# A change to a kernel

A Trainium2 kernel in raw Bass. Each change is traced through the code before it is run; then its result is given, and at the end why.

## The inputs

From the reference program:

~~~python
kernel_name = 'mk_recurrent_d4_jaxref_r8_c3e849'
~~~

The reference program's inputs, by name, type and shape:

~~~text
L0_attn_hidden_states: float32 [16, 256, 128]
L0_attn_alpha: float32 [1, 1, 128]
L0_attn_fc_w: float32 [128, 128]
L0_attn_fc_b: float32 [128]
L0_attn_fc_r_w: float32 [128, 128]
L0_attn_fc_r_b: float32 [128]
L0_attn_fc_i_w: float32 [128, 128]
L0_attn_fc_i_b: float32 [128]
L0_attn_fc_gate_w: float32 [128, 128]
L0_attn_fc_gate_b: float32 [128]
L0_attn_norm_w: float32 [128]
L0_attn_norm2_w: float32 [128]
L0_attn_mlp_gate_w: float32 [384, 128]
L0_attn_mlp_gate_b: float32 [384]
L0_attn_mlp_fc_w: float32 [384, 128]
L0_attn_mlp_fc_b: float32 [384]
L0_attn_out_w: float32 [128, 384]
L0_attn_out_b: float32 [128]
L0_ffn_wqkv: float32 [2, 128, 1536]
L0_ffn_q_scale: float32 [2, 64]
L0_ffn_k_scale: float32 [2, 64]
L0_ffn_wo: float32 [2, 512, 128]
L0_ffn_ln_g: float32 [2, 128]
L0_ffn_ln_b: float32 [2, 128]
L0_ffn_w1: float32 [2, 128, 682]
L0_ffn_b1: float32 [2, 682]
L0_ffn_w2: float32 [2, 341, 128]
L0_ffn_b2: float32 [2, 128]
L1_attn_w_attn: float32 [384, 128]
L1_attn_w_proj: float32 [128, 128]
L1_ffn_Wg: float32 [128, 8]
L1_ffn_bg: float32 [8]
L1_ffn_W1: float32 [8, 128, 512]
L1_ffn_b1: float32 [8, 512]
L1_ffn_W2: float32 [8, 512, 128]
L1_ffn_b2: float32 [8, 128]
L2_attn_Wqa: float32 [128, 64]
L2_attn_Wqb: float32 [64, 128]
L2_attn_Wkva: float32 [128, 32]
L2_attn_Wkvb: float32 [32, 64]
L2_attn_Wout: float32 [128, 128]
L2_attn_bout: float32 [128]
L2_ffn_W1: float32 [512, 128]
L2_ffn_b1: float32 [512]
L2_ffn_W2: float32 [128, 512]
L2_ffn_b2: float32 [128]
L3_attn_W_kv: float32 [128, 32]
L3_attn_g_kv: float32 [32]
L3_attn_W_kdec: float32 [32, 128]
L3_attn_W_vdec: float32 [32, 128]
L3_attn_W_q: float32 [128, 64]
L3_attn_W_qdec: float32 [64, 128]
L3_attn_W_krope: float32 [128, 512]
L3_attn_W_qrope: float32 [64, 512]
L3_attn_W_o: float32 [128, 128]
L3_ffn_w_freq_real: float32 [128, 128]
L3_ffn_w_freq_imag: float32 [128, 128]
L3_ffn_bias: float32 [128]
~~~

## The kernel

This version passes the check below. Parts that the changes do not touch are left out, as marked.

~~~python
from contextlib import ExitStack
import numpy as np
import concourse.bass as bass
from concourse import mybir
ALU = mybir.AluOpType
ACT = mybir.ActivationFunctionType
AX = mybir.AxisListType
F32 = mybir.dt.float32
BF16 = mybir.dt.bfloat16
I32, U32 = mybir.dt.int32, mybir.dt.uint32
P = 128
B, L = 16, 256
# ... lines 13 to 16 left out
H16, D8 = 16, 8
GW = 64
KEY_LAG, VALUE_LAG = 4, 6
# ... lines 20 to 25 left out
NEXP, EH = 8, 512
BIG = -1e30
CREDIT = 3
def const_cast():
# ... lines 30 to 40 left out
    parts = [("ident", ident), ("causal_q", causal), ("causal_k", causal.T), ("local_q0", local_q0),
# ... lines 42 to 49 left out
def const_local_rope():
    half = np.arange(0, D64, 2, dtype=np.float32)
# ... lines 52 to 60 left out
def const_rope8():
# ... lines 62 to 64 left out
    cos, sin = np.cos(fr)[:, d // 2].T, np.sin(fr)[:, d // 2].T
    return [("cos", cos), ("sin", np.where(d % 2 == 0, -1.0, 1.0)[:, None] * sin)]
def const_rope32():
    inv = np.float32(1.0) / np.float32(10000.0) ** (np.arange(0, 32, 2, dtype=np.float32) / np.float32(32))
    fr = np.outer(np.arange(L, dtype=np.float32), inv).astype(np.float32).astype(np.float64)
    cos, sin = [], []
# ... lines 71 to 91 left out
def widths(parts):
    at, where = 0, {}
# ... lines 94 to 97 left out
CAST = widths([(n, a.shape[1]) for n, a in const_cast()])
# ... lines 99 to 115 left out
def pack(tile, where):
    def part(name, lo=0, n=None, rows=P):
        at, width = where[name]
# ... lines 119 to 123 left out
def at_least(eng, sem, value):
    if isinstance(value, int) and value <= 0:
        return
    eng.wait_ge(sem, value)
# ... lines 128 to 134 left out
def layer_norm(k, call, src, dst, shift=False, affine=None, gate=None):
# ... lines 136 to 138 left out
    with ExitStack() as ctx:
# ... lines 140 to 144 left out
        if shift or gate is not None:
            @block.gpsimd
            def _(pool):
# ... lines 148 to 151 left out
                for t in range(NT):
                    if shift:
                        pool.wait_ge(s.ln_free, base + t + 1)
                        nc.gpsimd.tensor_copy(hs[0:64, t % U, :], src[0:64, cols(t)]).then_inc(s.ln_copied, 1)
# ... lines 156 to 177 left out
        def _(act):
            if gate is not None:
                for t in range(NT):
                    nc.scalar.activation(k.Y[:, cols(t)], k.Y[:, cols(t)], ACT.Silu).then_inc(s.silu, 1)
# ... lines 182 to 225 left out
def rms_norm(k, call, src, dst, weight, rows=P, mean="mean", before=None):
# ... lines 227 to 229 left out
    with ExitStack() as ctx:
# ... lines 231 to 264 left out
        def _(dve):
            nc.vector.tensor_scalar(wh[0:rows, :], weight, -0.5, None, ALU.mult).then_inc(s.rms_weight, 1)
            dve.wait_ge(s.rms_weight, call + 1)
# ... lines 268 to 360 left out
def recurrent_mixer(k, w, work):
    nc, s = k.nc, k.s
    XN, S, Y = k.XN, k.S, k.Y
# ... lines 364 to 367 left out
    sp = outer.enter_context(nc.sbuf_tensor("mix_sp", [P, 6], F32))
# ... lines 369 to 409 left out
    with outer as ctx:
# ... lines 411 to 433 left out
        def _(pool):
            for c in range(NC):
                cols = slice(c * 2 * TILE, (c + 1) * 2 * TILE)
                pool.wait_ge(s.decay, c + 1)
                nc.gpsimd.tensor_tensor(a2[:, c, :], R[:, cols], R[:, cols], ALU.mult).then_inc(s.decay2, 1)
            for t in range(NT):
                cols = slice(t * TILE, (t + 1) * TILE)
                pool.wait_ge(s.gated, t + 1)
                nc.gpsimd.tensor_tensor(Uv[:, cols], Uv[:, cols], XN[:, cols], ALU.add).then_inc(s.hs2, 1)
        @block.vector
        def _(dve):
            for c in range(NC):
                cols = slice(c * 2 * TILE, (c + 1) * 2 * TILE)
# ... lines 447 to 454 left out
            for t in range(NT):
                cols = slice(t * TILE, (t + 1) * TILE)
# ... lines 457 to 473 left out
def done(i, lag):
    return min(max(i - lag + 1, 0), B) if isinstance(i, int) else i - lag + 1
def live(i, lag):
    return not isinstance(i, int) or 0 <= i - lag < B
# ... lines 478 to 480 left out
LA_VALUE_LAG, LA_RING = 1, 2
LA_SCALED_FIRST = 2
LA_MAX_AT = 6
POOL_SCALED = [(1, 0, 0), (1, 1, 1), (1, 2, 0), (1, 3, 1), (0, 0, 0), (0, 1, 1)]
def local_attention(k, layer, w, rope, X0, Yd):
    nc, s, ps = k.nc, k.s, k.ps
    row0 = layer * B
    W65 = D64 + 1
    NS = 3
    NPOOL = len(POOL_SCALED)
    with ExitStack() as ctx:
        sb = lambda n, shape, dt=F32: ctx.enter_context(nc.sbuf_tensor(f"la{layer}_{n}", shape, dt))
# ... lines 493 to 501 left out
        ta = sb("ta", [P, 2, 2 * L])
        tb = sb("tb", [P, 2, 2 * L])
# ... lines 504 to 513 left out
        def scaled(n, g, j, e):
            part, chunk = placed(j, e)
            src = slice(32 * j, 32 * j + 32)
            to = QK[part:part + 32, n, g, :, :].rearrange("p (c a) t -> p c a t", a=2)[:, :, chunk, :]
            return to, rn[src, 2 * g:2 * g + 2, :], tc[src, g, :, e, :]
        @block.gpsimd
        def _(pool):
# ... lines 521 to 525 left out
            def step(i, n):
                b = row0 + i
                for x in range(H8):
                    if live(i, 0) and x == 0:
                        at_least(pool, s.la_vprod, 2 * (b - NS + 1) if live(i, NS) else 0)
                        nc.gpsimd.tensor_copy(hs[0:64, n, :], X0[0:64, bass.ds(i * L, L)]).then_inc(s.la_shifted, 1)
                        pool.wait_ge(s.la_shifted, 2 * b + 1)
                        nc.gpsimd.tensor_copy(hs[64:128, n, 1:L], X0[64:128, bass.ds(i * L, L - 1)]
# ... lines 534 to 542 left out
                    if live(i, 1) and x in (2, 3):
# ... lines 544 to 549 left out
                        for m in range(first, first + NPOOL // 2):
                            to, norm, src = scaled((n - 1) % NS, *POOL_SCALED[m])
                            nc.gpsimd.tensor_tensor(to, norm, src, ALU.mult).then_inc(s.la_qkp, 1)
                            pool.wait_ge(s.la_qkp, NPOOL * (b - 1) + m + 1)
                    if live(i, 0) and x in LA_PRODUCTS:
# ... lines 555 to 558 left out
                        nc.gpsimd.tensor_tensor(tc[:, p // 2, p % 2, :, :].rearrange("p e t -> p (e t)"), ta[:, p % 2, :],
                                                tb[:, p % 2, :], ALU.add).then_inc(s.la_rotated, 1)
            rows_pipeline(pool, step, 4, NS)
        @block.tensor
        def _(pe):
# ... lines 564 to 581 left out
            def head(n, h):
                part, chunk = placed(h % 4, 0)
                at = h // 4 * 2 + chunk
                return QK[part:part + 64, n, 0, at, :], QK[part:part + 64, n, 1, at, :]
# ... lines 586 to 631 left out
            def turn(i, half):
                b = row0 + i - 4
                pe.wait_ge(s.la_divided, 4 * b + 2 * (half + 1))
                bank6_read(i)
                at_least(pe, s.la_turned, 2 * b + half)
                pe.nop(nofuse=True)
                for c in range(2):
                    for q in range(2):
                        at = c * L + q * P
                        m = nc.tensor.transpose(ps[:, 6, at:at + P], ot[:, q, 2 * half + c, :], k.cf("identf"))
# ... lines 642 to 654 left out
            def step(i, n):
                for x in range(H8):
                    if live(i, 0) and x in LA_PRODUCTS:
                        product(i, n, LA_PRODUCTS[x])
                    row = 1 if x >= LA_MAX_AT else 2
                    if live(i, row):
                        maxima(i - row, (n - row) % NS, (x - LA_MAX_AT) % H8)
# ... lines 662 to 665 left out
                    row = 3 if x >= LA_VALUE_LAG else 4
                    if live(i, row):
                        values(i - row, (n - row) % NS, (x - LA_VALUE_LAG) % H8)
# ... lines 669 to 680 left out
        def _(act):
            act.wait_ge(s.la_init, 3 * (layer + 1))
            def step(i, n):
                b = row0 + i
                for x in range(H8):
# ... lines 686 to 696 left out
                    if live(i, 2) and x == 6:
# ... lines 698 to 700 left out
                        nc.scalar.copy(mT[:, (n - 2) % NS, :], ps[:, 6, 0:L]).then_inc(s.la_mt, 1)
# ... lines 702 to 708 left out
                    if live(i, 1) and x in (1, 2):
# ... lines 710 to 712 left out
                        nc.scalar.copy(V[:, (n - 1) % NS, x - 1, :, 0:D64], ps[:, 1 + x, :].rearrange("p (h d) -> p h d", d=D64)
                                       ).then_inc(s.la_vread, 1)
                    if live(i, 4) and x in (2, 3):
# ... lines 716 to 718 left out
                        nc.scalar.copy(oT[:, c:c + 2, :].rearrange("p c t -> p (c t)"), ps[:, 6, :]
# ... lines 720 to 722 left out
        def _(dve):
            for g, (c, si, one, two) in enumerate((("qc", "qs", "q1", "q2"), ("kc", "ks", "k1", "k2"))):
                nc.vector.tensor_scalar(tab[:, g, 0, :], rope(c), w(one), None, ALU.mult)
                nc.vector.tensor_scalar(tab[:, g, 1, :], rope(c), w(two), None, ALU.mult)
                nc.vector.tensor_scalar(tab[:, g, 2, :], rope(si), w(two), -1.0, ALU.mult, ALU.mult)
# ... lines 728 to 731 left out
            def rotate(i, p):
# ... lines 733 to 736 left out
                nc.vector.tensor_tensor(ta[:, p % 2, :], ps[:, p % 2, :], flat(tab[:, g, 0:2, :]), ALU.mult)
                nc.vector.tensor_tensor(tb[:, p % 2, 0:L], ps[:, p % 2, L:2 * L], tab[:, g, 2, :], ALU.mult)
                nc.vector.tensor_tensor(tb[:, p % 2, L:2 * L], ps[:, p % 2, 0:L], tab[:, g, 3, :], ALU.mult
# ... lines 740 to 751 left out
            def step(i, n):
                b = row0 + i
                for x in range(H8):
# ... lines 755 to 763 left out
                    if live(i, 4) and x == 5:
                        dve.wait_ge(s.la_out, b - 3)
                        nc.vector.tensor_tensor(Yd[:, bass.ds((i - 4) * L, L)], ps[:, 6, 0:L], X0[:, bass.ds((i - 4) * L, L)],
                                                ALU.add).then_inc(s.la_stored, 1)
                    row = 1 if x >= LA_MAX_AT else 2
                    h = (x - LA_MAX_AT) % H8
                    if live(i, row):
                        r = b - row
# ... lines 772 to 792 left out
                    if live(i, 1) and x in (2, 3):
                        half = own[:LA_SCALED_FIRST] if x == 2 else own[LA_SCALED_FIRST:]
# ... lines 795 to 799 left out
                        for g, j, e in half:
                            to, norm, src = scaled((n - 1) % NS, g, j, e)
                            m = nc.vector.tensor_tensor(to, norm, src, ALU.mult)
# ... lines 803 to 805 left out
def attention(k, call, slots, stack_dt, scale, rounds, value_from, value_w, out_w, out_b, make):
    nc, s, ps = k.nc, k.s, k.ps
    row0 = call * B
    rd0 = k.rounds
    sd0 = k.stack_dmas
    with ExitStack() as ctx:
        sb = lambda n, shape, dt=F32: ctx.enter_context(nc.sbuf_tensor(f"at{call}_{n}", shape, dt))
        a = Core()
        a.value_from = value_from
        a.row0, a.rd0, a.slots = row0, rd0, slots
        a.value_row = 1 if slots > 2 else 2
        xv = sb("xv", [a.value_from[0], slots, L])
        a.Qs = sb("qs", [P, slots, H16 * L], stack_dt)
        a.Ks = sb("ks", [P, slots, H16 * L], stack_dt)
        V = sb("v", [P, slots, 2, 2, 8 * GW + GW])
        nm = sb("nm", [P, 2, H16])
        nb = sb("nb", [P, 2, H16], BF16)
# ... lines 823 to 825 left out
        raw = sb("raw", [P, 2 * L])
        sums = sb("sums", [P, L])
        oT = sb("oT", [P, L])
        def heads(n, q, parity, half):
            lo = 4 * GW * parity + GW // 2 * half
# ... lines 831 to 833 left out
        hq = H16 // quarters
        nst = len(a.stack_loads(0, 0)) * quarters
        k.rounds += rounds * B
        k.stack_dmas += nst * B
# ... lines 838 to 843 stand in the diff
                def load(g):
                    r, nr = i - a.load_row, (n - a.load_row) % slots
                    b = row0 + r
                    if not live(i, a.load_row):
                        return
                    if g == 0:
                        sp.wait_ge(s.at_scratch, 32 * (b + 1))
                        sp.nop(nofuse=True)
                    at_least(sp, s.at_stacked, 16 * (sd0 + nst * r + nst // quarters * g))
                    sp.nop(nofuse=True)
                    if live(i, a.load_row + slots):
                        at_least(sp, s.at_keyed, H16 * (b - slots) + hq * (g + 1))
                        sp.nop(nofuse=True)
                    for dst, src in a.stack_loads(nr, g):
                        sp.dma_start(dst, src).then_inc(s.at_stacked, 16)
                for g in range(quarters // 2):
                    load(g)
                if live(i, 0):
# ... lines 862 to 866 left out
                    for dst, src in a.scratch_stores(n):
                        sp.dma_start(dst, src).then_inc(s.at_scratch, 16)
                for g in range(quarters // 2, quarters):
                    load(g)
# ... lines 871 to 876 stand in the diff
            for n in range(slots):
                for q in range(2):
                    for parity in range(2):
                        m = nc.gpsimd.memset(heads(n, q, parity, 1 - parity), 1.0)
            m.then_inc(s.at_init, 1)
            def step(i, n):
                b = row0 + i
                for x in range(H16):
                    if live(i, 0):
                        a.pool_round(pool, i, n, x)
                    if live(i, 4) and x == VALUE_LAG + 4:
                        pool.wait_ge(s.at_rec, b - 3)
                        at_least(pool, s.at_out, b - 4)
                        for g in range(4):
                            r = slice(32 * g, 32 * g + 32)
                            nc.gpsimd.tensor_tensor(oT[r, :], raw[r, g % 2 * L:(g % 2 + 1) * L], sums[r, :], ALU.mult
                                                    ).then_inc(s.at_divided, 1)
                            pool.wait_ge(s.at_divided, 4 * (b - 4) + g + 1)
                r = i + 1 - a.value_row
                if live(i, a.value_row - 1):
                    if live(i, a.value_row - 1 + slots):
                        at_least(pool, s.at_vprod, row0 + r - slots + 1)
                    nc.gpsimd.tensor_copy(xv[:, (n + 1 - a.value_row) % slots, :],
                                          value_from[1][0:value_from[0], bass.ds(r * L, L)]).then_inc(s.at_fetched, 1)
# ... lines 901 to 909 stand in the diff
                at_least(pe, s.at_vread, row0 + done(i - 1, a.value_row))
                at_least(pe, s.at_stored, row0 + done(i - 1, 4))
                pe.nop(nofuse=True)
                for q in range(2):
                    m = nc.tensor.transpose(ps[:, 1, q * P:(q + 1) * P], m2[:, q, :], k.cf("identf"))
                m.then_inc(s.at_shift, 1)
            def value_rows(i, n):
                pe.wait_ge(s.at_fetched, row0 + done(i, a.value_row))
# ... lines 918 to 923 left out
            def output(i):
                pe.wait_ge(s.at_divided, 4 * (row0 + i - 3))
                at_least(pe, s.at_vread, row0 + done(i, a.value_row))
# ... lines 927 to 929 left out
            def maxima(i, n, h):
                u = H16 * (row0 + i) + h
# ... lines 932 to 934 left out
                q, kk = a.Qs[:, n, h * L:(h + 1) * L], a.Ks[:, n, h * L:(h + 1) * L]
# ... lines 936 to 941 left out
            def keyed(i, n, h):
                u = H16 * (row0 + i) + h
# ... lines 944 to 946 left out
                q, kk = a.Qs[:, n, h * L:(h + 1) * L], a.Ks[:, n, h * L:(h + 1) * L]
# ... lines 948 to 950 left out
                nc.tensor.matmul(o[:, 0:128], k.cb("ident"), k.cb("causal_k"), start=False, stop=False)
                nc.tensor.matmul(o[:, 0:256], sel, mT[:, n, 0:256], start=False, stop=True)
                nc.tensor.matmul(o[:, 256:384], kk[:, 128:256], q[:, 128:256], start=True, stop=False)
                nc.tensor.matmul(o[:, 256:384], k.cb("ident"), k.cb("causal_k"), start=False, stop=False)
# ... lines 955 to 962 stand in the diff
                o = ps[row:row + GW, 7, g % 2 * L:(g % 2 + 1) * L]
                w = pr[:, h % RING, :]
                nc.tensor.matmul(o, V[:, n, 0, g // 2, lo:lo + GW], w[:, 0:L], start=(j == 0), stop=False)
                nc.tensor.matmul(o[:, P:L], V[:, n, 1, g // 2, lo:lo + GW], w[:, L:L + P], start=False, stop=(j == 3)
                                 ).then_inc(s.at_attended, 1)
            def step(i, n):
                for x in range(H16):
                    if live(i, 0) and x % ROUND == 0 and x // ROUND < rounds:
# ... lines 971 to 975 left out
                    for stage, lag in ((keyed, KEY_LAG), (values, VALUE_LAG)):
                        row = 3 + (x < lag)
                        if live(i, row):
                            stage(i - row, (n - row) % slots, (x - lag) % H16)
                    if live(i, a.value_row) and x == 7:
                        value_rows(i, (n - a.value_row) % slots)
                    if live(i, 4) and x == 14:
                        output(i)
# ... lines 984 to 997 stand in the diff
                        u = H16 * (b - row) + h
                        act.wait_ge(s.at_keyed, u + 1)
                        at_least(act, s.at_attended, u - RING + 1)
                        nc.scalar.activation(pr[:, h % RING, :], ps[:, 4 + h % 2, 0:384], ACT.Exp, scale=scale
                                             ).then_inc(s.at_prob, 1)
                    if live(i, 0):
                        a.act_round(act, i, n, x)
                    if live(i, 3) and x == 1:
                        act.wait_ge(s.at_shift, b - 2)
                        if live(i, 3 + slots):
# ... lines 1008 to 1019 stand in the diff
                        for q in range(2):
                            made = ps[:, 1, q * P:(q + 1) * P].rearrange("p (g r j d) -> p g r j d", r=2, j=4, d=D8)
                            for parity in range(2):
                                m = nc.scalar.copy(heads((n - a.value_row) % slots, q, parity, parity), made[:, :, parity])
                        m.then_inc(s.at_vread, 1)
# ... lines 1025 to 1034 stand in the diff
                    if live(i, 2):
                        dve.wait_ge(s.at_score, H16 * (b - 2) + x + 1)
                        if x == 0:
                            at_least(dve, s.at_m2, 3 * (b - 2))
                        nc.vector.tensor_reduce(nm[:, 0, x:x + 1], ps[:, 2 + x % 2, 0:128], AX.X, ALU.max, negate=True)
# ... lines 1040 to 1043 left out
                    if live(i, 4) and x == VALUE_LAG + 3:
                        dve.wait_ge(s.at_sums, b - 3)
                        nc.vector.reciprocal(sums[:], sums[:]).then_inc(s.at_rec, 1)
                    if live(i, 4) and x == 15:
                        dve.wait_ge(s.at_out, b - 3)
                        to = k.S[:, bass.ds((i - 4) * L, L)]
                        if out_b is None:
                            m = nc.vector.tensor_copy(to, ps[:, 1, 0:L])
# ... lines 1052 to 1057 stand in the diff
                    nc.vector.tensor_copy(nb[:], nm[:]).then_inc(s.at_m2, 1)
                    dve.wait_ge(s.at_m2, c + 1)
                    at_least(dve, s.at_shift, b - 2)
                    nc.vector.tensor_copy(m2[:, :, 0:H16], nb[:]).then_inc(s.at_m2, 1)
                    nc.vector.tensor_tensor(m2[:, :, 32:48], nm[:], nb[:], ALU.subtract).then_inc(s.at_m2, 1)
            rows_pipeline(dve, step, 4, slots)
def nothing(*_):
    pass
def split_stacks(k, a, sb, name):
    nc, s = k.nc, k.s
    a.parts = sb("parts", [P, 3, 2 * L], BF16)
# ... lines 1069 to 1071 left out
    def scratch_stores(n):
        return [(scr[n, j].rearrange("s p t -> p s t"), a.parts[:, :, j * L:(j + 1) * L]) for j in range(2)]
    def stack_loads(n, g):
        q, kk = (scr[n, j].rearrange("s (d h) t -> (s d) (h t)", h=H16) for j in range(2))
        return ([(a.Qs[0:24, n, :], q[0:24]), (a.Qs[24:40, n, :], q[0:16]), (a.Qs[40:48, n, :], q[0:8])]
                + [(a.Ks[8 * j:8 * j + 8, n, :], kk[0:8]) for j in range(3)]
                + [(a.Ks[24 + 8 * j:32 + 8 * j, n, :], kk[8:16]) for j in range(2)]
                + [(a.Ks[40:48, n, :], kk[16:24])])
    a.scratch_stores, a.stack_loads = scratch_stores, stack_loads
    a.wait_parts = lambda sp, i: sp.wait_ge(s.at_parts, a.row0 + i + 1)
    def leading(act, i, src):
        at_least(act, s.at_scratch, 32 * (a.row0 + i))
        nc.scalar.copy(a.parts[:, 0, :], src).then_inc(s.at_hi, 1)
    def rest(dve, i, src):
        dve.wait_ge(s.at_hi, a.row0 + i + 1)
        at_least(dve, s.at_parts, a.row0 + i)
        return nc.vector.tensor_tensor(a.res[:], src, a.parts[:, 0, :], ALU.subtract)
    def middle(act, i):
        act.wait_ge(s.at_res, a.row0 + i + 1)
        nc.scalar.copy(a.parts[:, 1, :], a.res[:]).then_inc(s.at_mid, 1)
    def last(pool, i):
        pool.wait_ge(s.at_mid, a.row0 + i + 1)
        nc.gpsimd.tensor_tensor(a.parts[:, 2, :], a.res[:], a.parts[:, 1, :], ALU.subtract).then_inc(s.at_parts, 1)
    a.leading, a.rest, a.middle, a.last = leading, rest, middle, last
def alibi_attention(k, w, alibi):
    nc, s, ps = k.nc, k.s, k.ps
# ... lines 1098 to 1123 stand in the diff
        a.product = product
        def act_round(act, i, n, x):
            if x == 2:
                act.wait_ge(s.at_product, a.rd0 + i + 1)
# ... lines 1128 to 1131 left out
        def vector_round(dve, i, n, x):
            if x == 3:
                a.rest(dve, i, ps[:, 0, :]).then_inc(s.at_res, 1)
                dve.wait_ge(s.at_res, a.row0 + i + 1)
                nc.vector.sem_inc(s.at_used, 1)
        a.vector_round = vector_round
    attention(k, 0, 3, BF16, float(1 / np.sqrt(8.0)), 1, (P, k.XN), w("wv"), w("wo"), None, make)
def rope8_attention(k, w, fold):
    nc, s, ps = k.nc, k.s, k.ps
# ... lines 1141 to 1158 stand in the diff
        def pool_round(pool, i, n, x):
            if x in (2, ROUND + 2):
                r = x // ROUND
                pool.wait_ge(s.at_used, a.rd0 + 2 * i + r + 1)
                at_least(pool, s.at_res, a.row0 + i)
                nc.gpsimd.tensor_tensor(tq[:, r, :], ta[:, r, :], tb[:, r, :], ALU.add).then_inc(s.at_sum, 1)
# ... lines 1165 to 1174 left out
    attention(k, 1, 3, BF16, float(D8 ** -0.5), 2, (P, k.XN), fold[:, 4, :], w("wo"), w("bo"), make)
def latent_attention(k, w, fold, kvn):
    nc, s, ps = k.nc, k.s, k.ps
    def make(a, sb):
        ta, tb = sb("ta", [P, 2, 2 * L]), sb("tb", [P, 2, 2 * L])
        qk = sb("parts", [P, 2, 5, L])
        scr = nc.dram_tensor("scratch_latent", (a.slots, 2, 5 * P, L), F32)
        a.load_groups, a.load_row = 4, 1
        def scratch_stores(n):
            return [(scr[n, j].rearrange("(c p) t -> p c t", p=P), qk[:, j, :, :]) for j in range(2)]
        def stack_loads(n, g):
            cols = slice(g * H16 // a.load_groups * L, (g + 1) * H16 // a.load_groups * L)
# ... lines 1187 to 1193 stand in the diff
            sp.wait_ge(s.at_sum, 2 * B + 4 * (i + 1))
        a.wait_parts = wait_parts
        def product(i, n, r):
            x = k.XN[:, bass.ds(i * L, L)]
            if r == 0:
                nc.tensor.matmul(ps[:, 0, 0:L], fold[:, 0:P], x, start=True, stop=True)
# ... lines 1200 to 1225 stand in the diff
        def pool_round(pool, i, n, x):
            p = x // ROUND
            if x % ROUND == 2 and 1 <= p < 5:
                c, e = (p - 1) % 2, p % 2
                pool.wait_ge(s.at_used, a.rd0 + 5 * i + p + 1)
                if p == 1:
                    at_least(pool, s.at_scratch, 32 * (a.row0 + i))
                nc.gpsimd.tensor_tensor(qk[:, (p - 1) // 2, 1 + c:4 + c:2, :], ta[:, e, :].rearrange("p (a t) -> p a t", a=2),
                                        tb[:, e, :].rearrange("p (a t) -> p a t", a=2), ALU.add).then_inc(s.at_sum, 1)
        a.pool_round = pool_round
    attention(k, 2, 2, F32, float(40.0 ** -0.5), 5, (32, kvn), w("vd", rows=32), w("wo"), None, make)
def experts(k, w, both):
    nc, s, ps = k.nc, k.s, k.ps
    NCH = N // P
    XT = NCH + NEXP - 1
    XN = k.XN
    tokens = k.Y
# ... lines 1243 to 1245 left out
    with ExitStack() as ctx:
        sb = lambda n, shape, dt=F32: ctx.enter_context(nc.sbuf_tensor(f"moe_{n}", shape, dt))
# ... lines 1248 to 1255 left out
        at = sb("at", [P, NCH, NEXP])
# ... lines 1257 to 1277 left out
        with nc.Block() as block:
# ... lines 1279 to 1285 left out
            def _(pool):
# ... lines 1287 to 1297 left out
                for c in range(NCH):
                    nc.gpsimd.indirect_dma_start(sorted_in, bass.IndirectOffsetOnAxis(place_i[:, c:c + 1], 0),
# ... lines 1300 to 1302 left out
            def _(pe):
                for t in range(NT):
                    nc.tensor.matmul(ps[0:NEXP, t, :], w("wg"), XN[:, t * TILE:(t + 1) * TILE], start=True, stop=True
# ... lines 1306 to 1311 left out
                for t in range(NT):
                    if t == 7:
                        pe.wait_ge(s.moe_tokens, 1)
                    for q in range(4):
                        at_ = t * TILE + q * P
                        m = nc.tensor.transpose(ps[:, 1 + t % 7, q * P:(q + 1) * P], XN[:, at_:at_ + P], k.cf("identf"))
# ... lines 1318 to 1322 left out
                nc.tensor.matmul(ps[:, 0, n:2 * n], k.cf("before"), flat, start=True, stop=True
                                 ).then_inc(s.moe_prefix, 1)
            @block.scalar
            def _(act):
# ... lines 1327 to 1330 left out
                for t in range(NT):
                    act.wait_ge(s.moe_back, t + 1)
                    nc.scalar.copy(tokens[:, t * TILE:(t + 1) * TILE], ps[:, 1 + t % 7, :]).then_inc(s.moe_tokens, 1)
            @block.vector
            def _(dve):
# ... lines 1336 to 1344 left out
                nc.vector.tensor_tensor(at[:], gs[:], best[:].unsqueeze(2).to_broadcast(wide), ALU.is_equal
                                        ).then_inc(s.moe_hot, 1)
                dve.wait_ge(s.moe_hot, 3)
                nc.vector.scalar_tensor_tensor(out=hot[:], in0=at[:], scalar=-16.0, in1=iota, op0=ALU.mult, op1=ALU.add
# ... lines 1349 to 1393 left out
        def has(i, lag):
            return not isinstance(i, int) or 0 <= i - lag < XT
        def chosen(eng, t):
            return eng.value_load(expert_i[0:1, bass.ds(t, 1)], min_val=0, max_val=NEXP - 1)
        with nc.Block() as block:
# ... lines 1399 to 1409 left out
            def _(pool):
                def step(i, n):
                    if has(i, 0):
                        if isinstance(i, int):
                            pool.wait_ge(s.moe_sorted, 16 if i < first else 32)
                        at_least(pool, s.moe_turned, i - 1)
                        nc.gpsimd.tensor_copy(xin[:, n, :], xs[:, bass.ds(i, 1), :].rearrange("p t d -> p (t d)")
                                              ).then_inc(s.moe_fetched, 1)
                    if isinstance(i, int) and i == first - 1:
# ... lines 1419 to 1421 left out
            def _(pe):
                def step(i, n):
                    e1 = chosen(pe, i - 1) if has(i, 1) else None
                    e2 = chosen(pe, i - 3) if has(i, 3) else None
                    if has(i, 1):
# ... lines 1427 to 1429 left out
                        nc.tensor.matmul(ps[:, 2 + m, :], xT[:, m, :], w("w1")[:, bass.ds(e1 * EH, EH)], start=True, stop=True
# ... lines 1431 to 1445 left out
                    if has(i, 3):
# ... lines 1447 to 1450 left out
                        for c in range(EH // P):
                            mm = nc.tensor.matmul(ps[:, 6 + m, 0:P], hT[:, m, c * P:(c + 1) * P],
                                                  w("w2")[:, bass.ds(e2 * EH + c * P, P)], start=(c == 0),
# ... lines 1454 to 1457 left out
            def _(act):
                def step(i, n):
# ... lines 1460 to 1464 left out
                    if has(i, 0):
                        act.wait_ge(s.moe_turned, i + 1)
                        at_least(act, s.moe_hidden, i - 1)
                        nc.scalar.copy(xT[:, n, :], ps[:, n, 0:P]).then_inc(s.moe_features, 1)
                tile_pipeline(act, step)
            @block.vector
            def _(dve):
                def step(i, n):
# ... lines 1473 to 1475 left out
                    if has(i, 1):
# ... lines 1477 to 1479 left out
                        nc.vector.tensor_tensor(hr[:, m, :], ps[:, 2 + m, :], wb("b1")[:, bass.ds(e1 * EH, EH)], ALU.add
                                                ).then_inc(s.moe_biased, 1)
                    if has(i, 3):
                        t = i - 3
                        dve.wait_ge(s.moe_out, t + 1)
                        nc.vector.tensor_tensor(ys[:, bass.ds(t, 1), :].rearrange("p t d -> p (t d)"), ps[:, 6 + m, 0:P],
                                                wb("b2")[:, bass.ds(e2 * P, P)], ALU.add).then_inc(s.moe_stored, 1)
                tile_pipeline(dve, step)
        GR = 8
        with nc.Block() as block:
            @block.gpsimd
            def _(pool):
                for c in range(NCH):
# ... lines 1493 to 1496 left out
                    nc.gpsimd.indirect_dma_start(xs[:, c, :], None, sorted_out,
                                                 bass.IndirectOffsetOnAxis(place_i[:, c:c + 1], 0)).then_inc(gathered, 16)
# ... lines 1499 to 1507 left out
            def _(act):
                for t in range(NT):
                    act.wait_ge(s.moe_back, NT + t + 1)
                    nc.scalar.copy(k.Y[:, t * TILE:(t + 1) * TILE], ps[:, t, :])
def ternary(k, call, wt):
    nc, s, ps = k.nc, k.s, k.ps
    n = 512
    with ExitStack() as ctx:
        part = ctx.enter_context(nc.sbuf_tensor(f"tern_part{call}", [P, 2], F32))
        lim = ctx.enter_context(nc.sbuf_tensor(f"tern_lim{call}", [P, 3], F32))
        lowt = ctx.enter_context(nc.sbuf_tensor(f"tern_low{call}", [P, n], F32))
        hi = ctx.enter_context(nc.sbuf_tensor(f"tern_hi{call}", [P, n], F32))
        block = ctx.enter_context(nc.Block())
        @block.vector
        def _(dve):
            base = 8 * call
# ... lines 1524 to 1527 left out
            dve.wait_ge(s.tern_mean, call + 1)
# ... lines 1529 to 1535 left out
            dve.wait_ge(s.tern_step, 2 * call + 1)
            nc.vector.tensor_tensor(wt, wt, lowt[:], ALU.add).then_inc(s.tern_step, 1)
            nc.vector.sem_inc(s.tern, 1)
        @block.tensor
        def _(pe):
            pe.wait_ge(s.tern, 8 * call + 1)
            nc.tensor.matmul(ps[:, 0, 0:1], k.cf("mean"), part[:, 0:1], start=True, stop=True).then_inc(s.tern_mean, 1)
def fold_products(k, sem, jobs):
    nc, ps = k.nc, k.ps
    done = k.folds
    k.folds += len(jobs)
    with nc.Block() as block:
        @block.tensor
        def _(pe):
            for j, (out, pairs) in enumerate(jobs):
# ... lines 1551 to 1553 left out
                mm.then_inc(k.s.fold, 1)
        @block.vector
        def _(dve):
            for j, (out, pairs) in enumerate(jobs):
                m, n = out.shape[0], out.shape[-1]
                dve.wait_ge(k.s.fold, done + j + 1)
                nc.vector.tensor_copy(out, ps[0:m, j, 0:n]).then_inc(k.s.folded, 1)
def gated_linear(k, call, weight, bias, src, out):
    nc, s, ps = k.nc, k.s, k.ps
    base = call * NT
    cols = lambda t: slice(t * TILE, (t + 1) * TILE)
    with nc.Block() as block:
        @block.tensor
        def _(pe):
            for t in range(NT):
                nc.tensor.matmul(ps[:, t, :], weight, src[:, cols(t)], start=True, stop=True).then_inc(s.lin_product, 1)
        @block.scalar
        def _(act):
            for t in range(NT):
                act.wait_ge(s.lin_product, t + 1)
                nc.scalar.activation(k.Y[:, cols(t)], ps[:, t, :], ACT.Silu, bias=bias).then_inc(s.silu, 1)
        @block.vector
        def _(dve):
            for t in range(NT):
                dve.wait_ge(s.silu, base + t + 1)
                nc.vector.tensor_tensor(k.Y[:, cols(t)], k.S[:, cols(t)], k.Y[:, cols(t)], ALU.mult).then_inc(s.gate_times, 1)
                dve.wait_ge(s.gate_times, base + t + 1)
                nc.vector.tensor_tensor(k.X[:, cols(t)], k.X[:, cols(t)], k.Y[:, cols(t)], ALU.add).then_inc(s.gate_added, 1)
# ... lines 1582 to 1587 left out
class Signals:
    def __init__(self, new):
# ... lines 1590 to 1597 left out
        self.cast = new("cast")
# ... lines 1599 to 1678 left out
        self.at_init = new("at_init")
        self.at_vprod = new("at_vprod")
        self.at_fetched = new("at_fetched")
        self.at_used = new("at_used")
# ... lines 1683 to 1690 left out
        self.at_divided = new("at_divided")
        self.at_attended = new("at_attended")
        self.at_sums = new("at_sums")
        self.at_raw = new("at_raw")
        self.at_zeroed = new("at_zeroed")
# ... lines 1696 to 1702 left out
        self.at_content = new("at_content")
        self.alibi_loaded = new("alibi_loaded")
        self.alibi_cast = new("alibi_cast")
        self.alibi_rows = new("alibi_rows")
# ... lines 1707 to 1736 left out
        self.fold = new("fold")
# ... lines 1738 to 1743 left out
def program(nc, x, cast, conf, rope0, alibi_q, alibi_k, l0a, l0f0, l0f1, l1, moe, moeb, l2, l3, out, stop=99):
    with ExitStack() as ctx:
# ... lines 1746 to 1748 left out
        sb = lambda n, shape, dt=F32: ctx.enter_context(nc.sbuf_tensor(n, shape, dt))
        k.X, k.XN, k.S, k.Y = (sb(n, [P, N]) for n in ("x", "xn", "s", "y"))
        castt = sb("cast", [P, CAST[1]], BF16)
# ... lines 1752 to 1754 left out
        k.ps = ctx.enter_context(nc.psum_tensor("ps", [P, 8, TILE], F32))
        k.shifts = k.rounds = k.stack_dmas = k.folds = 0
        raw = k.Y[:, 0:CAST[1]]
# ... lines 1758 to 1764 left out
        with stack:
            new = lambda n, shape, dt=F32: stack.enter_context(nc.sbuf_tensor(n, shape, dt))
            f0, f1, r0 = new("w_l0f0", [P, W_L0F[1]]), new("w_l0f1", [P, W_L0F[1]]), new("w_l0t", [P, W_L0T[1]])
            with nc.sbuf_tensor("w_l0a", [P, W_L0A[1]], F32) as a0:
                with nc.Block() as block:
                    @block.sync
                    def _(sp):
# ... lines 1772 to 1775 left out
                        sp.dma_start(raw, cast).then_inc(s.load_const, 16)
# ... lines 1777 to 1782 left out
                    def _(dve):
                        nc.vector.memset(k.eps5[:], 1e-5).then_inc(s.credit, 1)
                        nc.vector.memset(k.eps6[:], 1e-6).then_inc(s.credit, 1)
                        nc.vector.sem_inc(s.ln_free, U)
                        nc.vector.sem_inc(s.rms_free, U)
                        nc.vector.sem_inc(s.ff_gelu, CREDIT)
                        nc.vector.sem_inc(s.ff_value_used, CREDIT)
                        nc.vector.sem_inc(s.ff_hid_used, CREDIT)
                        nc.vector.sem_inc(s.ff_out_used, 2)
                        nc.vector.sem_inc(s.mix_used, 2)
                        dve.wait_ge(s.load_const, 32)
                        nc.vector.tensor_copy(castt[:], raw).then_inc(s.cast, 1)
# ... lines 1795 to 1813 left out
            for layer, t in enumerate((f0, f1)):
                w = pack(t, W_L0F[0])
                src = k.XN if layer == 0 else k.Y
# ... lines 1817 to 1846 left out
        with ExitStack() as inner:
            t2 = inner.enter_context(nc.sbuf_tensor("w_l2", [P, W_L2[1]], F32))
            fold = inner.enter_context(nc.sbuf_tensor("l2_fold", [P, 5, P], F32))
# ... lines 1850 to 1869 left out
        with ExitStack() as inner:
            t3 = inner.enter_context(nc.sbuf_tensor("w_l3", [P, W_L3[1]], F32))
            fold = inner.enter_context(nc.sbuf_tensor("l3_fold", [P, 5 * P], F32))
# ... lines 1873 to 1892 left out
def lay(where, **parts):
    packed = np.zeros((P, where[1]), np.float32)
    for name, a in parts.items():
        at, n = where[0][name]
# ... lines 1897 to 1905 left out
def padded(a, sizes):
    out, at = [], 0
# ... lines 1908 to 1911 left out
def kernel(**inputs):
# ... lines 1913 to 1954 left out
    packs["l2"] = lay(W_L2, qaT=a["Wqa"].T, qb=a["Wqb"][:, DH], qbr=a["Wqb"][:, swap], kvaT=a["Wkva"].T, kb=kb[:, DH],
                      kbr=kb[:, swap], vb=vb, wo=a["Wout"], bo=col(a["bout"]),
                      cos=dict(const_rope8())["cos"], sin=dict(const_rope8())["sin"],
# ... lines 1958 to 1970 left out
~~~

## The check

Each version is built for the chip and then run in the instruction-level simulator with its race detector on. The run must end, and the outputs must be finite and agree with the reference within bounds. A version can fail by a data race, a semaphore race, a deadlock, NaN or inf, wrong values, a read of memory that it has not written, or a refusal by the build. The simulator fills memory that was never written with NaN and refuses most reads of bytes that still belong to an earlier tile.

## Change 1, to the kernel above

~~~diff
--- before.py
+++ after.py
@@ -838,6 +838,7 @@
         block = ctx.enter_context(nc.Block())
         @block.sync
         def _(sp):
+            a.load_constant_rows(sp)
             sp.wait_ge(s.at_zeroed, 2 * (call + 1))
             a.fill_constant_rows(sp)
             def step(i, n):
@@ -871,6 +872,7 @@
             rows_pipeline(sp, step, 4, slots)
         @block.gpsimd
         def _(pool):
+            nc.gpsimd.memset(a.Ks[:], 0.0).then_inc(s.at_zeroed, 1)
             nc.gpsimd.memset(V[:], 0.0).then_inc(s.at_init, 1)
             nc.gpsimd.memset(m2[:], 0.0).then_inc(s.at_init, 1)
             pool.wait_ge(s.at_init, 3 * call + 2)
@@ -901,9 +903,9 @@
             rows_pipeline(pool, step, 4, slots)
         @block.tensor
         def _(pe):
-            pe.wait_ge(s.at_init, 3 * (call + 1))
             def product(i, n, r):
-                at_least(pe, s.at_used, rd0 + rounds * i + r)
+                before = r - 2 if r >= 2 else rounds - 1 - (rounds - 1 - r) % 2 - rounds
+                at_least(pe, s.at_used, rd0 + rounds * i + before + 1)
                 a.product(i, n, r).then_inc(s.at_product, 1)
             def shifts(i):
                 pe.wait_ge(s.at_m2, 3 * (row0 + i - 2))
@@ -955,8 +957,9 @@
                 nc.tensor.matmul(o[:, 256:384], sel, mT[:, n, 128:256], start=False, stop=True).then_inc(s.at_keyed, 1)
             def values(i, n, h):
                 pe.wait_ge(s.at_prob, H16 * (row0 + i) + h + 1)
+                if h % 8 == 0:
+                    at_least(pe, s.at_raw, 2 * (row0 + i) - 1 + h // 8)
                 if h == 0:
-                    at_least(pe, s.at_raw, row0 + i)
                     pe.wait_ge(s.at_vread, row0 + i + 1)
                 g, j = h // 4, h % 4
                 lo, row = 4 * GW * (g % 2) + GW * j, GW * (g // 2)
@@ -984,14 +987,16 @@
             rows_pipeline(pe, step, 4, slots)
         @block.scalar
         def _(act):
-            act.wait_ge(s.at_init, 3 * (call + 1))
+            a.act_init(act)
             def step(i, n):
                 b = row0 + i
                 for x in range(H16):
-                    if live(i, 4) and x == VALUE_LAG:
-                        act.wait_ge(s.at_attended, H16 * (b - 3))
-                        at_least(act, s.at_divided, 4 * (b - 4))
-                        nc.scalar.copy(raw[:], ps[:, 7, :]).then_inc(s.at_raw, 1)
+                    for half, at, row in ((0, VALUE_LAG + 8, 3), (1, VALUE_LAG, 4)):
+                        if live(i, row) and x == at:
+                            act.wait_ge(s.at_attended, H16 * (b - row) + 8 * (half + 1))
+                            at_least(act, s.at_divided, 4 * (b - row))
+                            r = slice(64 * half, 64 * half + 64)
+                            nc.scalar.copy(raw[r, :], ps[r, 7, :]).then_inc(s.at_raw, 1)
                     row = 3 + (x < KEY_LAG)
                     if live(i, row):
                         h = (x - KEY_LAG) % H16
@@ -1008,12 +1013,14 @@
                             at_least(act, s.at_keyed, H16 * (b - 2 - slots))
                         nc.scalar.copy(mT[:, (n - 3) % slots, :], ps[:, 1, 0:L]).then_inc(s.at_mt, 1)
                     if live(i, 4) and x == VALUE_LAG + 1:
-                        act.wait_ge(s.at_raw, b - 3)
+                        act.wait_ge(s.at_raw, 2 * (b - 3))
                         for g in range(4):
                             r = g // 2 * GW + GW // 2 * (1 - g % 2)
                             m = nc.scalar.copy(sums[32 * g:32 * g + 32, :], raw[r:r + 32, g % 2 * L:(g % 2 + 1) * L])
                         m.then_inc(s.at_sums, 1)
                     if live(i, a.value_row) and x == 9:
+                        if isinstance(i, int) and i == a.value_row:
+                            act.wait_ge(s.at_init, 3 * (call + 1))
                         act.wait_ge(s.at_vprod, b + 1 - a.value_row)
                         if live(i, a.value_row + slots):
                             at_least(act, s.at_attended, H16 * (b + 1 - a.value_row - slots))
@@ -1025,10 +1032,7 @@
             rows_pipeline(act, step, 4, slots)
         @block.vector
         def _(dve):
-            for st in (a.Qs, a.Ks):
-                nc.vector.memset(st[:], 0.0).then_inc(s.at_zeroed, 1)
-            a.vector_init(dve)
-            dve.wait_ge(s.at_init, 3 * (call + 1))
+            nc.vector.memset(a.Qs[:], 0.0).then_inc(s.at_zeroed, 1)
             def step(i, n):
                 b = row0 + i
                 for x in range(H16):
@@ -1052,6 +1056,8 @@
                         else:
                             m = nc.vector.tensor_scalar(to, ps[:, 1, 0:L], out_b, None, ALU.add)
                         m.then_inc(s.at_stored, 1)
+                if isinstance(i, int) and i == 2:
+                    dve.wait_ge(s.at_init, 3 * (call + 1))
                 if live(i, 2):
                     c = 3 * (b - 2)
                     dve.wait_ge(s.at_max, H16 * (b - 1))
@@ -1098,26 +1104,24 @@
     def make(a, sb):
         split_stacks(k, a, sb, "alibi")
         half = H16 * L // 2
-        rows16 = sb("alibi", [64, half], BF16)
+        rows16 = sb("alibi", [P, half], BF16)
+        parts = [(j, c, slice(32 * j + 64 * c, 32 * j + 64 * c + 6)) for j in range(2) for c in range(2)]
         a.pool_round = lambda pool, i, n, x: a.last(pool, i) if x == 6 else None
+        def load(sp):
+            for j, c, r in parts:
+                sp.dma_start(k.Y[r, 0:half], alibi[j][:, c * half:(c + 1) * half]).then_inc(s.alibi_loaded, 16)
+        a.load_constant_rows = load
         def fill(sp):
-            for j in range(2):
-                sp.dma_start(k.Y[32 * j:32 * j + 6, :], alibi[j]).then_inc(s.alibi_loaded, 16)
-            for c in range(2):
-                sp.wait_ge(s.alibi_cast, 2 * (c + 1))
-                for n in range(a.slots):
-                    for st, r in ((a.Qs, 0), (a.Ks, 32)):
-                        sp.dma_start(st[48:54, n, c * half:(c + 1) * half], rows16[r:r + 6, :]).then_inc(s.alibi_rows, 16)
-                sp.wait_ge(s.alibi_rows, 32 * a.slots * (c + 1))
+            sp.wait_ge(s.alibi_cast, 1)
+            for n in range(a.slots):
+                for j, c, r in parts:
+                    sp.dma_start((a.Qs, a.Ks)[j][48:54, n, c * half:(c + 1) * half], rows16[r, :]).then_inc(s.alibi_rows, 16)
+            sp.wait_ge(s.alibi_rows, 64 * a.slots)
         a.fill_constant_rows = fill
-        def init(dve):
-            dve.wait_ge(s.alibi_loaded, 32)
-            for c in range(2):
-                at_least(dve, s.alibi_rows, 32 * a.slots * c)
-                for j in range(2):
-                    r = slice(32 * j, 32 * j + 6)
-                    nc.vector.tensor_copy(rows16[r, :], k.Y[r, c * half:(c + 1) * half]).then_inc(s.alibi_cast, 1)
-        a.vector_init = init
+        def cast(act):
+            act.wait_ge(s.alibi_loaded, 64)
+            nc.scalar.copy(rows16[:], k.Y[:, 0:half]).then_inc(s.alibi_cast, 1)
+        a.act_init = cast
         def product(i, n, r):
             nc.tensor.matmul(ps[:, 0, 0:L], w("wq"), k.XN[:, bass.ds(i * L, L)], start=True, stop=True)
             return nc.tensor.matmul(ps[:, 0, L:2 * L], w("wk"), k.XN[:, bass.ds(i * L, L)], start=True, stop=True)
@@ -1141,18 +1145,18 @@
     def make(a, sb):
         split_stacks(k, a, sb, "rope8")
         ta, tb, tq = sb("ta", [P, 2, L]), sb("tb", [P, 2, L]), sb("tq", [P, 2, L])
-        a.fill_constant_rows = a.vector_init = nothing
+        a.load_constant_rows = a.fill_constant_rows = a.act_init = nothing
         def product(i, n, r):
-            nc.tensor.matmul(ps[:, 0, 0:L], fold[:, 2 * r, :], k.XN[:, bass.ds(i * L, L)], start=True, stop=True)
-            return nc.tensor.matmul(ps[:, 0, L:2 * L], fold[:, 2 * r + 1, :], k.XN[:, bass.ds(i * L, L)], start=True, stop=True)
+            nc.tensor.matmul(ps[:, 6 * r, 0:L], fold[:, 2 * r, :], k.XN[:, bass.ds(i * L, L)], start=True, stop=True)
+            return nc.tensor.matmul(ps[:, 6 * r, L:2 * L], fold[:, 2 * r + 1, :], k.XN[:, bass.ds(i * L, L)], start=True, stop=True)
         a.product = product
         def vector_round(dve, i, n, x):
             if x in (1, ROUND + 1):
                 r = x // ROUND
                 dve.wait_ge(s.at_product, a.rd0 + 2 * i + r + 1)
                 at_least(dve, s.at_sum, 2 * i + r - 1)
-                nc.vector.tensor_tensor(ta[:, r, :], ps[:, 0, 0:L], w("cos"), ALU.mult)
-                nc.vector.tensor_tensor(tb[:, r, :], ps[:, 0, L:2 * L], w("sin"), ALU.mult).then_inc(s.at_used, 1)
+                nc.vector.tensor_tensor(ta[:, r, :], ps[:, 6 * r, 0:L], w("cos"), ALU.mult)
+                nc.vector.tensor_tensor(tb[:, r, :], ps[:, 6 * r, L:2 * L], w("sin"), ALU.mult).then_inc(s.at_used, 1)
             if x == 9:
                 a.rest(dve, i, tq[:].rearrange("p a t -> p (a t)")).then_inc(s.at_res, 1)
         a.vector_round = vector_round
@@ -1187,7 +1191,7 @@
             return [(st[0:5 * P // H16, n, cols], scr[n, j].rearrange("(d h) t -> d (h t)", h=H16)[:, cols])
                     for j, st in enumerate((a.Qs, a.Ks))]
         a.scratch_stores, a.stack_loads = scratch_stores, stack_loads
-        a.fill_constant_rows = a.vector_init = nothing
+        a.load_constant_rows = a.fill_constant_rows = a.act_init = nothing
         def wait_parts(sp, i):
             sp.wait_ge(s.at_content, i + 1)
             sp.nop(nofuse=True)
@@ -1200,26 +1204,27 @@
                 return nc.tensor.matmul(ps[:, 0, L:2 * L], w("kd", rows=32), kvn[0:32, bass.ds(i * L, L)], start=True, stop=True)
             c = (r - 1) % 2
             src = fold[:, P:5 * P] if r < 3 else w("kr")
-            nc.tensor.matmul(ps[:, 0, 0:L], src[:, c * P:(c + 1) * P], x, start=True, stop=True)
-            return nc.tensor.matmul(ps[:, 0, L:2 * L], src[:, (c + 2) * P:(c + 3) * P], x, start=True, stop=True)
+            nc.tensor.matmul(ps[:, r % 2 * 6, 0:L], src[:, c * P:(c + 1) * P], x, start=True, stop=True)
+            return nc.tensor.matmul(ps[:, r % 2 * 6, L:2 * L], src[:, (c + 2) * P:(c + 3) * P], x, start=True, stop=True)
         a.product = product
         def act_round(act, i, n, x):
             if x == 1:
                 act.wait_ge(s.at_product, a.rd0 + 5 * i + 1)
                 at_least(act, s.at_scratch, 32 * (a.row0 + i))
                 nc.scalar.copy(qk[:, :, 0, :], ps[:, 0, :].rearrange("p (a t) -> p a t", a=2)).then_inc(s.at_content, 1)
-                act.wait_ge(s.at_content, i + 1)
-                nc.scalar.sem_inc(s.at_used, 1)
         a.act_round = act_round
         def vector_round(dve, i, n, x):
             p = x // ROUND
+            if x == 2:
+                dve.wait_ge(s.at_content, i + 1)
+                nc.vector.sem_inc(s.at_used, 1)
             if x % ROUND == 1 and 1 <= p < 5:
                 c, e = (p - 1) % 2, p % 2
                 dve.wait_ge(s.at_product, a.rd0 + 5 * i + p + 1)
                 at_least(dve, s.at_sum, 2 * B + 4 * i + p - 2)
-                two = ps[:, 0, :].rearrange("p (a t) -> p a t", a=2)
+                two = ps[:, 6 * e, :].rearrange("p (a t) -> p a t", a=2)
                 sin = w("sin", c * 2 * L, 2 * L)
-                nc.vector.tensor_tensor(ta[:, e, :], ps[:, 0, :], w("cos", c * 2 * L, 2 * L), ALU.mult)
+                nc.vector.tensor_tensor(ta[:, e, :], ps[:, 6 * e, :], w("cos", c * 2 * L, 2 * L), ALU.mult)
                 nc.vector.tensor_tensor(tb[:, e, 0:L], two[:, 1, :], sin[:, 0:L], ALU.mult)
                 nc.vector.tensor_tensor(tb[:, e, L:2 * L], two[:, 0, :], sin[:, L:2 * L], ALU.mult).then_inc(s.at_used, 1)
         a.vector_round = vector_round
~~~

### Trace

**Step 1. Hunks in order.**
- SP: `a.load_constant_rows(sp)` moves ahead of the `at_zeroed` wait.
- Pool: takes over `memset(a.Ks[:], 0.0)`, incrementing `at_zeroed`.
- PE: loses its `at_init` wait. `product` waits on `at_used` with a new offset, for two alternating PSUM banks (0 and 6).
- PE `values`: waits on `at_raw` at h = 0 and h = 8, counted two per row.
- ACT: the `at_init` wait becomes `a.act_init(act)`. Bank 7 is copied to `raw` in two 64-partition halves. The `at_sums` producer waits on the doubled count, and `at_init` is awaited at `i == a.value_row`.
- DVE: keeps only the Qs memset, and awaits `at_init` at `i == 2`.
- Alibi: `rows16` becomes [P, half], filled by four loads into `k.Y`, one ACT cast and twelve fills.
- rope8 and latent: odd rounds use bank 6. In latent, the round-0 `at_used` increment moves from ACT to DVE.

**Step 2. Do the zeroed stacks stay ordered before their loads?**
SP waits `s.at_zeroed, 2 * (call + 1)`. Each call contributes one increment from Pool (Ks) and one from DVE (Qs), so both are needed for the total. Fills and `load(g)` come after it in SP's stream, and a DMA is issued only once the wait passes. No memset can follow a load.

**Step 3. Alibi rows: partitions and counts.**
`parts` gives (0,0)→0:6, (0,1)→64:70, (1,0)→32:38, (1,1)→96:102; these are disjoint. Four loads × 16 = 64, which `act.wait_ge(s.alibi_loaded, 64)` requires in full. The Trainium skill's DMA page says only the full count means the data landed.
The cast increments `alibi_cast` to 1, and SP waits for 1. Fills number 3 slots × 4 = 12, or 192 = `64 * a.slots`. Destination columns `c * half:(c + 1) * half` match the source's 2048, and rows 48:54 lie outside the 0:48 that `stack_loads` writes. `rows16` costs the same bytes per partition at 64 or 128 rows.

**Step 4. Does the cast read unwritten bytes of `k.Y`?**
`nc.scalar.copy(rows16[:], k.Y[:, 0:half])` reads all 128 partitions, but only 24 rows are freshly loaded. The setup writes `k.Y[:, 0:CAST[1]]` on all partitions, though its width is unprinted. The layer-0 loop uses `k.Y` as a source (`src = k.XN if layer == 0 else k.Y`). The call order is left out, but the weights packed as l2 and l3 belong to calls 1 and 2, which places call 0 in layer 1, after the layer-0 loop. The other rows then hold old finite values, and fills read only the four slices. No printed line shows an unwritten read, so a little doubt stays.
Nothing printed in alibi's block uses `k.Y` otherwise, so the earlier load position meets no competitor there.

**Step 5. What did the removed `at_init` waits protect?**
`at_init` covers V zero, m2 zero and V's ones. V is written by ACT at x = 9; the first time is i = `value_row` (1 or 2), directly behind the moved wait. PE reads V only after `s.at_vread`. m2 is written by DVE in `live(i, 2)`, first at i = 2, and the new wait stands just ahead of that section. PE's transposes of m2 wait `at_m2`.
The DVE reduce inside the x loop writes `nm`, not m2. Prologue steps must be integers for `live` to skip unfinished rows, so i = 1 and i = 2 are integers, although `rows_pipeline` is unprinted. Each first access keeps its order.

**Step 6. The `product` count.**
- rounds = 1: before = −1, so the wait is rd0 + i, as earlier.
- rounds = 2: r = 0 gives −2, wait 2i − 1, meaning round 0 of row i − 1 has been read (bank 0). r = 1 gives −1, wait 2i (bank 6).
- rounds = 5: r = 0 → 5i (previous r = 4, bank 0); r = 1 → 5i − 1 (previous r = 3, bank 6); r = 2, 3, 4 → 5i + 1, +2, +3, two rounds back in the same bank.

Banks printed elsewhere in `attention` are 1, 2–3, 4–5 and 7; 6 is free. rope8 reads `6 * r`; latent reads `6 * e` with e = p % 2, matching `r % 2 * 6`. Round 0 is even, so ACT's copy still reads bank 0.

**Step 7. Latent `at_used` increment on DVE.**
Could `nc.vector.sem_inc` overtake an unfinished increment from the previous row's p = 4? DVE first waits `at_content, i + 1`; that copy waits product 5i + 1, and PE issued that product only after `at_used` reached rd0 + 5i. All older increments have therefore completed. Later ones come after it in DVE's stream, so a count names one set of rounds.
Could DVE's wait at x = 2 hang? ACT's copy at x = 1 needs PE's x = 0 product and scratch stores of row i − 1. Those stores need Pool's and DVE's work of step i − 1, plus keyed heads of that step. None needs DVE at step i beyond x = 2, so no cycle closes.

**Step 8. Bank 7 in halves.**
Heads 0–7 have g = 0, 1 and row = 0; heads 8–15 have row = 64. For row i − 3, head 7 is issued at x = 13, and ACT copies half 0 at x = 14 after attended ≥ 16·row + 8. Head 15 of row i − 4 runs at x = 5; half 1 is copied at x = 6 after 16·row + 16. The counts match.
PE overwrites half 0 of row R at h = 0 after `at_raw` ≥ 2R − 1: R − 1 complete rows plus half 0 of row R − 1. At h = 8 it waits 2R, meaning half 1 of row R − 1. For R = 0 the values are −1 and 0, skipped. For call 1, R = 16 gives 31 and 32, met by call 0.
May ACT read 0:64 while PE writes 64:128 of the same bank? The Trainium skill's PSUM page says different quadrants of one bank may be accessed together, and `first_mm` clears only written quadrants. These halves are whole quadrants, so neither conflict nor lost bits arises.

**Step 9. `raw` reuse, and ACT progress.**
Half 0 of row i − 3 overwrites `raw` at x = 14 after `at_divided` ≥ 4·(b − 3), which is row i − 4's divide at Pool x = 10. That divide follows `at_rec`, hence `at_sums`, hence ACT's own reads at x = 7. Half 1 waits 4·(b − 4). The sums wait `2 * (b - 3)` is exactly both halves through row b − 4; half 0 of the next row comes only at x = 14.
ACT at x = 14 needs Pool x = 10, which needs DVE x = 9 and ACT x = 7, all earlier. Head 7's probabilities come from ACT x = 11. The last row, 15, has half 0 at i = 18 and half 1 at i = 19, both live. No hang is visible.

**Step 10. Weighing.**
Counts, banks and halves all close. The riskiest new access is ACT's half-bank read beside PE's writes to the other half; it is closed by `at_least(pe, s.at_raw, 2 * (row0 + i) - 1 + h // 8)` with the quadrant rule. Residual doubt lies in the whole-partition read of `k.Y` and the unprinted `rows_pipeline`. The forecast is a pass.

Verdict before the run: it passes the check (chance of passing: 86 in 100).

### Result

The version passed the check.

## Why change 1 passed

A near version failed with a semaphore race:

~~~text
SemaphoreRace: DVE (I-29434) increments semaphore 192:at_used from 49 to 50 and is not ordered after PE (I-25546)'s wait for it >= 49, which can be met by Activation (I-28566) (incremented it to 49) and also by this update: on hardware the wait may pass after either.
~~~

From that version to this one:

~~~diff
--- before.py
+++ after.py
@@ -1213,14 +1213,13 @@
                 at_least(act, s.at_scratch, 32 * (a.row0 + i))
                 nc.scalar.copy(qk[:, :, 0, :], ps[:, 0, :].rearrange("p (a t) -> p a t", a=2)).then_inc(s.at_content, 1)
-                act.wait_ge(s.at_content, i + 1)
-                nc.scalar.sem_inc(s.at_used, 1)
         a.act_round = act_round
         def vector_round(dve, i, n, x):
             p = x // ROUND
+            if x == 2:
+                dve.wait_ge(s.at_content, i + 1)
+                nc.vector.sem_inc(s.at_used, 1)
             if x % ROUND == 1 and 1 <= p < 5:
                 c, e = (p - 1) % 2, p % 2
                 dve.wait_ge(s.at_product, a.rd0 + 5 * i + p + 1)
-                if p == 1:
-                    dve.wait_ge(s.at_content, i + 1)
                 at_least(dve, s.at_sum, 2 * B + 4 * i + p - 2)
                 two = ps[:, 6 * e, :].rearrange("p (a t) -> p a t", a=2)
~~~

The weakest place is `at_used` in the latent call. With two banks, `product` waits two rounds back from round 2 on, so PE may run ahead while increments of neighbouring rounds are still to come. The count names one set of rounds only if those increments are themselves ordered, or the later ones are ordered after the wait.

The near version let ACT post round 0's increment (`nc.scalar.sem_inc(s.at_used, 1)`), and DVE post the others. DVE waited for `at_content` only at `p == 1`, and that orders after ACT's copy, not after ACT's separate `sem_inc`. The message shows the outcome: PE's wait for 49 could be met by Activation's increment to 49 or by DVE's update to 50. 49 is rd0 + 1, with rd0 = 16 + 32 = 48: by the new formula, the wait of row 0's round 2. It is meant to say that bank 0 has been read; DVE's round-1 increment could have satisfied it instead.

In this version DVE posts every latent increment: `dve.wait_ge(s.at_content, i + 1)` and `nc.vector.sem_inc(s.at_used, 1)` at x = 2, before its round-1 work. The rule, from the message: an increment that could also meet a wait must be ordered after that wait, unless it is ordered after the increments that the wait counted. The second half is inferred from the pass.

On a chip. No chip run of this version is shown, and a pass in the simulator leaves that open.

The trace in hindsight. The forecast was right. Step 7 decided it: it found that "Later ones come after it in DVE's stream, so a count names one set of rounds", the property that the near version lacked. Step 6 has the value that the message shows: r = 2 waits rd0 + 5i + 1, which is 49 at i = 0. Step 4 rested on left-out lines for the call order and for the writers of `k.Y`; the pass settles in the simulator that the full-partition cast reads no unwritten bytes. Step 5's integer prologue rested on the unprinted `rows_pipeline`; the pass bears it out for this run. Step 8's claim about quadrants of one bank agrees with the Trainium skill's PSUM page.

To carry over. When a change lets a consumer wait further back on a counter that two engines increment, check that each increment that the wait does not count is ordered after the wait or after the increments that it counted; a wait on the other engine's data semaphore does not cover that engine's separate `sem_inc`.
